# A change to a kernel

A Trainium2 kernel in Tile. Each change is traced through the code before it is run; then its result is given, and at the end why.

## The kernel

This version passes the check below. Parts that the changes do not touch are left out, as marked.

~~~python
import math
from contextlib import ExitStack
import concourse.bass as bass
import concourse.tile as tile
from concourse import mybir
from concourse.masks import make_identity
from concourse._compat import with_exitstack
F32 = mybir.dt.float32
FR = mybir.dt.float32r
AF = mybir.ActivationFunctionType
ALU = mybir.AluOpType
AX = mybir.AxisListType
PSUM = bass.MemoryType.PSUM
DRAM = bass.MemoryType.DRAM
P = 128
D = 512
NC = D // P
H = 16
HD = 32
FEAT = 128
TB = 512
NT = TB // P
E = 8
TOPK = 6
F = 256
NF = F // P
LN_EPS = 1e-5
Z_EPS = 1e-8
LAG = 3
SC = 4
GROUP = 2
# ... lines 32 to 58 left out
):
    nc = tc.nc
    tokens = x.shape[0]
    nblk = tokens // TB
    bpb = nblk // batches
    keys = ctx_t.shape[1] // batches
    const = ctx.enter_context(tc.tile_pool(name="const", bufs=1))
    big = ctx.enter_context(tc.tile_pool(name="big", bufs=17))
    work = ctx.enter_context(tc.tile_pool(name="work", bufs=4))
    small = ctx.enter_context(tc.tile_pool(name="small", bufs=4))
    ps = ctx.enter_context(tc.tile_pool(name="ps", bufs=8 - SC, space=PSUM))
    sc = ctx.enter_context(tc.tile_pool(name="sc", bufs=SC, space=PSUM))
    dram = ctx.enter_context(tc.tile_pool(name="dram", bufs=1, space=DRAM))
    summed_up = ctx.enter_context(ExitStack())
    rows = ctx.enter_context(ExitStack())
    rowp = rows.enter_context(tc.tile_pool(name="rowp", bufs=1, side="right"))
    kvp = summed_up.enter_context(tc.tile_pool(name="kvp", bufs=4, side="right"))
    attending = ctx.enter_context(ExitStack())
    early = attending.enter_context(tc.tile_pool(name="early", bufs=5))
    ident = const.tile([P, P], F32, name="ident")
    make_identity(nc, ident)
    power = const.tile([P, 1], F32, name="power")
    nc.gpsimd.memset(power, -0.5)
    ones = const.tile([P, HD], F32, name="ones")
    nc.gpsimd.memset(ones, 1.0)
    def chunked(w):
        return w.rearrange("(c p) n -> p c n", p=P)
    def bank(name):
        return ps.tile([P, 512], F32, tag="ps", name=name)
    def eight(shape, dtype, name):
        return big.tile(shape, dtype, tag="b8", name=name)
    def half(name, dtype=F32):
        return work.tile([P, 512], dtype, tag="kp", name=name, bufs=9)
    def pair_of(name, n=TB):
        return work.tile([P, 2, n], FR, tag="hl", name=name, bufs=4)
    def tile_of(d, b, t):
        at = b * TB + t * P
        return d[at : at + P, :]
    def load_row(d, name):
        row = rowp.tile([P, D], F32, tag="row", name=name)
        nc.sync.dma_start(out=row, in_=d.to_broadcast([P, D]))
        return row
    def low(dst, src, hi, eng=None):
        (eng or nc.vector).tensor_tensor(dst, src, hi.bitcast(F32), ALU.subtract)
    def load_weight(w, name):
        raw = eight([P, NC, w.shape[1]], F32, f"raw_{name}")
        for k in range(NC):
            nc.sync.dma_start(out=raw[:, k], in_=w[k * P : (k + 1) * P, :])
        return [raw[:, k] for k in range(NC)]
# ... lines 108 to 121 left out
    TERMS = ((0, 0), (1, 0), (0, 1))
    def product(dst, pairs):
        todo = [(a[i], b[j]) for a, b in pairs for i, j in TERMS]
        for n, (a, b) in enumerate(todo):
            nc.tensor.matmul(dst, lhsT=a, rhs=b, start=n == 0, stop=n == len(todo) - 1)
            yield
    def project(dst, w, col, src):
        return product(
            dst,
            [
                (
                    (w[0][:, k, col : col + P], w[1][:, k, col : col + P]),
                    (src[0][:, k, :], src[1][:, k, :]),
                )
                for k in range(NC)
            ],
        )
    def times(dst, src, t, w):
        rows = slice(t * P, (t + 1) * P)
        return product(
            dst,
            [
                ((src[0][:, k, rows], src[1][:, k, rows]), (w[0][:, k, :], w[1][:, k, :]))
                for k in range(w[0].shape[1])
            ],
        )
    class Dense:
        def __init__(self):
            self.waiting = []
            self.timed = []
        def add(self, *parts):
            self.waiting += parts
        def after(self, n, do):
            self.timed.append([n, do])
        def tick(self):
            for timer in self.timed:
                timer[0] -= 1
            due = [t for t in self.timed if t[0] <= 0]
            self.timed = [t for t in self.timed if t[0] > 0]
            for _, do in due:
                do()
        def fill(self, n=None):
            while (self.waiting or self.timed) and (n is None or n > 0):
                if self.waiting:
                    try:
                        next(self.waiting[0])
                    except StopIteration:
                        self.waiting.pop(0)
                        continue
                self.tick()
                n = n and n - 1
        def run(self):
            while self.waiting:
                self.fill(1)
        def until(self, made, key):
            while key not in made:
                self.fill(1)
    dense = Dense()
    class Columns:
        first = True
        def batch(self):
            self.first = True
        def matmul(self, *args, **kw):
            ins = nc.tensor.matmul(*args, **kw)
            tc.keep_in_program_order(ins)
    columns = Columns()
    def fl(k, f):
        return int((k + 1) * f + 1e-6) - int(k * f + 1e-6)
    def normalize(xs, name, xn=None, pinned=False):
        xn = xs if xn is None else xn
        st = small.tile([P, 6], F32, tag="st", name=f"st_{name}")
        mv = small.tile([P, 2], F32, tag="mv", name=f"mv_{name}")
        sd = small.tile([P, 1], F32, tag="sd", name=f"sd_{name}")
        rs = small.tile([P, 1], F32, tag="rs", name=f"rs_{name}")
# ... lines 196 to 204 left out
    def transposed(xn, xt, t, name):
        pt = ps.tile([P, NC, P], F32, tag="ps", name=f"pt_{name}")
        for c in range(NC):
            nc.tensor.transpose(pt[:, c, :], xn[:, c * P : (c + 1) * P], ident)
        rows = slice(t * P, (t + 1) * P)
        nc.scalar.copy(xt[0][:, :, rows], pt)
        low(xt[1][:, :, rows], pt, xt[0][:, :, rows])
    def layernorm(d, b, at, xts, name, loaded=None):
        made = {}
        def values(t):
            if t == 0:
                xts[b] = new_xt(f"{name}{b}")
            tile = load_tile(d, at, t, f"{name}{b}_") if loaded is None else loaded[:, t]
            made[t] = normalize(tile, f"{name}{b}_{t}")
            yield from ()
        def turn(t):
            transposed(made.pop(t), xts[b], t, f"{name}{b}_{t}")
            yield
            yield
        return [values(t) for t in range(NT)], [turn(t) for t in range(NT)]
    def new_xt(name):
        return [eight([P, NC, TB], FR, f"{n}_{name}") for n in ("xh", "xl")]
    def load_block(d, name):
        whole = eight([P, NT, D], F32, name)
        nc.gpsimd.dma_start(out=whole, in_=d.rearrange("(t p) d -> p t d", p=P))
        return whole
    def load_tile(d, b, t, name):
        xs = work.tile([P, D], F32, tag="xs", name=f"xs{name}{b}_{t}", bufs=5)
        nc.sync.dma_start(out=xs, in_=tile_of(d, b, t))
        return xs
    def stack(dst, d, parts=(0, 1, 0)):
        for r, part in enumerate(parts):
            nc.sync.dma_start(
                out=dst[r * HD : (r + 1) * HD].bitcast(F32),
                in_=d[part].rearrange("(h d) n -> d h n", d=HD),
            )
    def store_pair(d, hl):
        nc.sync.dma_start(out=d.rearrange("r p n -> p r n"), in_=hl.bitcast(F32))
    open_early = [True]
    def out_tile(name, src, dst, row, parts, w):
        if open_early:
            xs = early.tile([P, D], F32, tag="eq", name=f"xr_{name}")
        else:
            xs = work.tile([P, D], F32, tag="xs", name=f"xr_{name}", bufs=5)
        nc.sync.dma_start(out=xs, in_=src)
        nc.gpsimd.tensor_tensor(xs, xs, row, ALU.add)
        po = bank(f"po_{name}")
        yield from product(po, [(part, (w[0][:, c, :], w[1][:, c, :])) for c, part in enumerate(parts)])
        nc.vector.tensor_tensor(xs, xs, po, ALU.add)
        dense.after(8, lambda: nc.sync.dma_start(out=dst, in_=xs))
    x1 = [dram.tile([TB, D], F32, name=f"x1_{b}") for b in range(nblk)]
    x2 = [dram.tile([TB, D], F32, name=f"x2_{b}") for b in range(nblk)]
# ... lines 257 to 266 left out
    for t in range(NT):
        pt = ps.tile([P, NC, P], F32, tag="ps", name=f"pt_a0_{t}")
# ... lines 269 to 285 left out
    qd = [[dram.tile([2, P, TB], F32, name=f"qd{b}_{c}") for c in range(NC)] for b in range(nblk)]
    stks, vas, kps = {}, {}, {}
    def to_heads(hl, d, src):
        nc.scalar.copy(hl[:, 0], src)
        low(hl[:, 1], src, hl[:, 0])
        store_pair(d, hl)
    def features(src, name, e=None):
        e = half(f"e_{name}") if e is None else e
        nc.scalar.activation(e, src, AF.Relu, scale=-1.0)
        nc.scalar.activation(e, e, AF.Exp, scale=-1.0)
        nc.vector.scalar_tensor_tensor(e, src, 0.0, e, ALU.max, ALU.add)
        return e
    def key_chunk(b, c):
        pk = bank(f"pk{b}_{c}")
        yield from project(pk, wk, c * P, xts[b])
        kd = dram.tile([2, P, TB], F32, tag=f"kd{c}", name=f"kd{b}_{c}", bufs=2)
        to_heads(pair_of(f"khl{b}_{c}"), kd, pk)
        def read():
            stks[b, c] = eight([3 * HD, 4, TB], FR, f"kst{b}_{c}")
            stack(stks[b, c], kd)
        dense.after(8, read)
    def value_tile(b, t):
        if t == 0:
            vas[b] = eight([P, NT, D], F32, f"va{b}")
        pv = bank(f"pv{b}_{t}")
        yield from times(pv, xts[b], t, wv)
        nc.scalar.copy(vas[b][:, t], pv)
    def query_chunk(b, c):
        pq = bank(f"pq{b}_{c}")
        yield from project(pq, wq, c * P, xts[b])
        to_heads(pair_of(f"qhl{b}_{c}"), qd[b][c], pq)
    def key_features(b, c, t):
        if (b % bpb, c, t) == (0, 0, 0):
            bt = b // bpb
            kaccs.append(eight([P, H * FEAT], F32, f"kacc{bt}"))
            nc.gpsimd.memset(kaccs[bt], 0.0)
        rows = slice(t * P, (t + 1) * P)
        pp = sc.tile([P, 4, FEAT], F32, tag="sc", name=f"pp{b}_{c}_{t}")
        for h in range(4):
            head = slice((4 * c + h) * FEAT, (4 * c + h + 1) * FEAT)
            nc.tensor.matmul(
                pp[:, h], lhsT=stks[b, c][:, h, rows], rhs=pst[:, head], start=True, stop=True
            )
        kp = features(pp.rearrange("p h f -> p (h f)"), f"k{b}_{c}_{t}")
        acc = kaccs[b // bpb][:, c * 512 : (c + 1) * 512]
        nc.gpsimd.tensor_tensor(acc, acc, kp, ALU.add)
        kps[b, c, t] = kp
    def key_values(b, c, t):
        bt = b // bpb
        if len(pkvs) == bt:
            pkvs.append(ps.tile([P, NC, FEAT], F32, tag="ps", name=f"pkv{bt}"))
            made_kv.append(0)
        kp = kps.pop((b, c, t))
        for h in range(4):
            col = (4 * c + h) * HD
            columns.matmul(
                pkvs[bt][h * HD : (h + 1) * HD, c, :],
                lhsT=vas[b][:, t, col : col + HD],
                rhs=kp[:, h * FEAT : (h + 1) * FEAT],
                start=made_kv[bt] == 0,
                stop=b % bpb == bpb - 1 and t == NT - 1,
                skip_group_check=True,
            )
        made_kv[bt] += 1
        if made_kv[bt] == bpb * NC * NT:
            summary(bt)
    def summary(bt):
        kvt = work.tile([P, NC, FEAT], F32, tag="kp", name=f"kvt{bt}", bufs=9)
        nc.vector.tensor_copy(kvt, pkvs[bt])
        pt = ps.tile([P, NC, P], F32, tag="ps", name=f"ptkv{bt}")
        for c in range(NC):
            nc.tensor.transpose(pt[:, c, :], kvt[:, c, :], ident)
        kvs.append(kvp.tile([P, H, HD], F32, tag="kv", name=f"kv{bt}"))
        nc.vector.tensor_copy(
            kvs[bt].rearrange("p h d -> p (h d)"), pt.rearrange("p c n -> p (c n)")
        )
        ksz = kvp.tile([P, NC, 4, HD], F32, tag="kv", name=f"ksz{bt}")
        nc.gpsimd.memset(ksz, 0.0)
        kszs.append(ksz)
        pks = bank(f"pks{bt}")
        for c in range(NC):
            nc.tensor.matmul(
                pks[c * HD : (c + 1) * HD, :],
                lhsT=ones,
                rhs=kaccs[bt][:, c * 512 : (c + 1) * 512],
                start=True,
                stop=True,
            )
        ks = half(f"ks{bt}")
        nc.vector.tensor_copy(ks, pks)
        dense.fill(0)
        pt = ps.tile([P, 4, P], F32, tag="ps", name=f"ptks{bt}")
        for h in range(4):
            nc.tensor.transpose(pt[:, h, :], ks[:, h * FEAT : (h + 1) * FEAT], ident)
        for c in range(NC):
            nc.vector.tensor_copy(ksz[:, c, :, c : c + 1], pt[:, :, c * HD : c * HD + 1])
    for b in range(nblk):
        ln, tr = layernorm(x, b + 1, b + 1, xts, "a") if b + 1 < nblk else ([], [])
        dense.add(key_chunk(b, 0), value_tile(b, 0), value_tile(b, 1), key_chunk(b, 1))
        dense.add(value_tile(b, 2), *ln[:1], value_tile(b, 3), *ln[1:2], key_chunk(b, 2), *ln[2:3])
        dense.add(*tr[:1], query_chunk(b, 0), *ln[3:], *tr[1:2], key_chunk(b, 3))
        dense.add(*tr[2:3], query_chunk(b, 1), *tr[3:], query_chunk(b, 2), query_chunk(b, 3))
    qsts, qps, pds, nums, numd, zrs, zds, ats = {}, {}, {}, {}, {}, {}, {}, {}
    def load_queries(b, c):
        qsts[b, c] = eight([3 * HD, 4, TB], FR, f"qst{b}_{c}")
        stack(qsts[b, c], qd[b][c])
    def query_features(b, c, h):
        head = slice((4 * c + h) * FEAT, (4 * c + h + 1) * FEAT)
        pp = sc.tile([P, TB], F32, tag="sc", name=f"pqp{b}_{c}_{h}")
        nc.tensor.matmul(pp, lhsT=pst[:, head], rhs=qsts[b, c][:, h, :], start=True, stop=True)
        e = None
        if b < bpb and h:
            e = early.tile([P, TB], F32, tag="eq", name=f"eq{b}_{c}_{h}")
        qps[b, c, h] = features(pp, f"q{b}_{c}_{h}", e)
    def numerators(b, c):
        if c == 0:
            if b < bpb:
                numd[b] = dram.tile([P, NC, TB], F32, name=f"numd{b}")
            else:
                nums[b] = eight([P, NC, TB], F32, f"num{b}")
        pn = bank(f"pn{b}_{c}")
        for h in (3, 2, 1, 0):
            columns.matmul(
                pn[h * HD : (h + 1) * HD, :],
                lhsT=kvs[b // bpb][:, 4 * c + h, :],
                rhs=qps[b, c, h],
                start=True,
                stop=True,
            )
        if b < bpb:
            num = half(f"num{b}_{c}")
            nc.vector.tensor_copy(num, pn)
            dense.after(8, lambda: nc.sync.dma_start(out=numd[b][:, c], in_=num))
        else:
            nc.vector.tensor_copy(nums[b][:, c], pn)
    def denominators(b, c):
        if c == 0:
            pds[b] = bank(f"pd{b}")
        for h in range(4):
            columns.matmul(
                pds[b][h * HD : (h + 1) * HD, :],
                lhsT=kszs[b // bpb][:, c, h, :],
                rhs=qps.pop((b, c, h)),
                start=c == 0,
                stop=c == NC - 1,
                skip_group_check=True,
            )
        if c == NC - 1:
            reciprocals(b, pds.pop(b))
    def reciprocals(b, pd):
        den = half(f"den{b}")
        nc.vector.tensor_scalar(den, pd, Z_EPS, None, ALU.add)
        dd = dram.tile([4, NC, TB], F32, name=f"dd{b}")
        for h in range(4):
            nc.sync.dma_start(out=dd[h], in_=den[h * HD : h * HD + NC, :])
        z = small.tile([P, H * TB // P], F32, tag="z", name=f"z{b}", bufs=1)
        flat = "h c n -> (h c n)"
        zd = dram.tile([4, NC, TB], F32, name=f"zd{b}")
        def turned():
            nc.sync.dma_start(out=z, in_=dd.rearrange(flat).rearrange("(p n) -> p n", p=P))
        def stored():
            tc.keep_in_program_order(nc.vector.reciprocal(z, z))
            nc.sync.dma_start(out=zd.rearrange(flat).rearrange("(p n) -> p n", p=P), in_=z)
        dense.after(10, turned)
        dense.after(60 if b < bpb - 1 else 26 if b < nblk - 1 else 24, stored)
        zds[b] = zd
    def load_numerators(b):
        nums[b] = eight([P, NC, TB], F32, f"num{b}")
        nc.gpsimd.dma_start(out=nums[b], in_=numd[b])
    def load_reciprocals(b, c):
        two = pair_of(f"zr{b}_{c}").bitcast(F32)
        for h in range(4):
            nc.sync.dma_start(
                out=two[h * HD : (h + 1) * HD],
                in_=zds[b][h : h + 1, c : c + 2].to_broadcast([HD, 2, TB]),
            )
        for i in range(2):
            zrs[b, c + i] = two[:, i]
    def attended(b, c):
        if c == 0:
            ats[b] = [eight([P, NC, TB], FR, f"at{b}_{i}") for i in range(2)]
        at = nums[b][:, c]
        nc.gpsimd.tensor_tensor(at, at, zrs.pop((b, c)), ALU.mult)
        nc.scalar.copy(ats[b][0][:, c], at)
        low(ats[b][1][:, c], at, ats[b][0][:, c])
    def attention_out(b, t):
        if not 0 <= b < nblk:
            return
        rows = slice(t * P, (t + 1) * P)
        hi, lo = ats[b]
        parts = [(hi[:, c, rows], lo[:, c, rows]) for c in range(NC)]
        yield from out_tile(f"a{b}_{t}", tile_of(x, b, t), tile_of(x1[b], 0, t), bout, parts, wout)
    def attention_outs(b):
        return [attention_out(b, t) for t in range(NT)]
    scale = 1.0 / math.sqrt(HD)
    heads_rows = 4 * keys
    nj = -(-heads_rows // P)
    pairs = []
    for h in range(4):
        for j in range(nj):
            first, last = max(h * keys, j * P), min((h + 1) * keys, (j + 1) * P)
            if first < last:
                pairs.append((h, j, first - j * P, last - j * P, first - h * keys))
    order = sorted(range(len(pairs)), key=lambda i: ([p[0] for p in pairs[:i]].count(pairs[i][0]), i))
    nkeys = batches * keys
    bq_sb = const.tile([P, NC], F32, name="bq_sb")
    bk_sb = const.tile([P, NC], F32, name="bk_sb")
    nc.sync.dma_start(out=bq_sb, in_=bq)
    nc.sync.dma_start(out=bk_sb, in_=bk)
    ckd = [dram.tile([2, P, nkeys], F32, name=f"ckd{c}") for c in range(NC)]
    vd = [dram.tile([keys, D], F32, name=f"vd{bt}") for bt in range(batches)]
    ct = []
    def context_load():
        craw = eight([P, NC, nkeys], F32, "craw")
        nc.sync.dma_start(out=craw, in_=chunked(ctx_t))
        for i in range(2):
            ct.append(eight([P, NC, nkeys], FR, f"ct{i}"))
        nc.scalar.copy(ct[0], craw)
        low(ct[1], craw, ct[0], nc.gpsimd)
    def context_key(c, w):
        pk = bank(f"xpk{c}")[:, :nkeys]
        yield from project(pk, w, c * P, ct)
        kf = half(f"kf{c}")[:, :nkeys]
        nc.vector.tensor_scalar(kf, pk, bk_sb[:, c : c + 1], scale, ALU.add, ALU.mult)
        hl = pair_of(f"xkhl{c}", nkeys)
        nc.scalar.copy(hl[:, 0], kf)
        low(hl[:, 1], kf, hl[:, 0])
        store_pair(ckd[c], hl)
    def context_value(bt, first, w, row):
        n = min(P, keys - first)
        at = bt * keys + first
        pv = bank(f"xpv{bt}_{first}")
        yield from product(
            pv[:n, :],
            [
                (
                    (ct[0][:, k, at : at + n], ct[1][:, k, at : at + n]),
                    (w[0][:, k, :], w[1][:, k, :]),
                )
                for k in range(NC)
            ],
        )
        v = half(f"v{bt}_{first}")
        nc.vector.tensor_tensor(v[:n], pv[:n, :], row[:n], ALU.add)
        nc.sync.dma_start(out=vd[bt][first : first + n], in_=v[:n])
    ksts, vbds = {}, {}
    def load_keys(bt, c):
        ksts[bt, c] = res.tile([3 * HD, 4, keys], FR, tag="keys", name=f"xkst{bt}_{c}", bufs=4)
        for r, part in enumerate((0, 0, 1)):
            nc.gpsimd.dma_start(
                out=ksts[bt, c][r * HD : (r + 1) * HD].bitcast(F32),
                in_=ckd[c][part].rearrange("(h d) n -> d h n", d=HD)[
                    :, :, bt * keys : (bt + 1) * keys
                ],
            )
    def load_values(bt):
        vbd = vbp.tile([P, NC, len(pairs), HD], F32, tag="vbd", name=f"vbd{bt}")
        nc.gpsimd.memset(vbd, 0.0)
        for i, (h, _, r0, r1, key) in enumerate(pairs):
            nc.sync.dma_start(
                out=vbd[r0:r1, :, i, :],
                in_=vd[bt][key : key + r1 - r0].rearrange("k (c h d) -> k c h d", c=NC, h=4)[
                    :, :, h, :
                ],
            )
        vbds[bt] = vbd
    qts, xsts, es, atts, cxs, xs1 = {}, {}, {}, {}, {}, {}
    def cross_query(b, c):
        if b >= nblk:
            return
        pq = bank(f"xpq{b}_{c}")
        yield from project(pq, xwq, c * P, qts[b])
        hl = pair_of(f"xhl{b}_{c}")
        bias = bq_sb[:, c : c + 1]
        nc.scalar.activation(hl[:, 0], pq, AF.Identity, bias=bias)
        nc.vector.scalar_tensor_tensor(
            hl[:, 1], pq, bias, hl[:, 0].bitcast(F32), ALU.add, ALU.subtract
        )
        d = dram.tile([2, P, TB], F32, tag=f"xqd{c}", name=f"xqd{b}_{c}", bufs=2)
        store_pair(d, hl)
        def read():
            xsts[b, c] = eight([3 * HD, 4, TB], FR, f"xst{b}_{c}")
            stack(xsts[b, c], d)
        dense.after(30 if b > 1 else 18, read)
    def scores(b, c, t):
        name = f"{b}_{c}_{t}"
        bt = b // bpb
        nb = small.tile([P, 4], F32, tag="nb", name=f"nb{name}")
        sm = small.tile([P, 4], F32, tag="sm", name=f"sm{name}")
        e = work.tile([P, 4, keys], F32, tag="kp", name=f"xe{name}", bufs=9)
        for g in range(2):
            two = slice(2 * g, 2 * g + 2)
            psc = sc.tile([P, 2, keys], F32, tag="sc", name=f"psc{name}_{g}")
            for i in range(2):
                h = 2 * g + i
                nc.tensor.matmul(
                    psc[:, i],
                    lhsT=xsts[b, c][:, h, t * P : (t + 1) * P],
                    rhs=ksts[bt, c][:, h, :],
                    start=True,
                    stop=True,
                )
            nc.vector.tensor_reduce(nb[:, two], psc, AX.X, ALU.max, negate=True)
            for i in range(2):
                h = 2 * g + i
                nc.scalar.activation(
                    e[:, h, :], psc[:, i], AF.Exp, bias=nb[:, h : h + 1],
                    accum_out=sm[:, h : h + 1],
                )
        nc.vector.reciprocal(sm, sm)
        nc.gpsimd.tensor_tensor(e, e, sm.unsqueeze(2).to_broadcast([P, 4, keys]), ALU.mult)
        es[b, c, t] = e.rearrange("p h k -> p (h k)")
    def turn(b, c, t):
        whole = nj - 1
        left = heads_rows - whole * P
        if t == 0:
            atts[b, c] = (
                eight([P, whole, TB], F32, f"att{b}_{c}"),
                half(f"rest{b}_{c}"),
                ps.tile([P, NT, P], F32, tag="ps", name=f"tail{b}_{c}"),
            )
        e = es.pop((b, c, t))
        att, rest, tail = atts[b, c]
        pt = ps.tile([P, whole, P], F32, tag="ps", name=f"xpt{b}_{c}_{t}")
        for j in range(whole):
# ... lines 611 to 618 left out
    def values(b, c):
        if c == 0:
            cxs[b] = [eight([P, NC, TB], FR, f"cx{b}_{i}") for i in range(2)]
        att, rest, _ = atts.pop((b, c))
        pc = bank(f"pc{b}_{c}")
        seen = [0] * 4
        for i in order:
# ... lines 626 to 628 left out
            nc.tensor.matmul(
                pc[h * HD : (h + 1) * HD, :],
                lhsT=vbds[b // bpb][:n, c, i, :],
                rhs=att[:, j, :] if j < nj - 1 else rest[:n],
                start=seen[h] == 0,
# ... lines 634 to 639 left out
    def cross_out(b, t):
        if b < 0:
            return
        hi, lo = cxs[b]
        rows = slice(t * P, (t + 1) * P)
        parts = [(hi[:, c, rows], lo[:, c, rows]) for c in range(NC)]
        yield from out_tile(f"x{b}_{t}", tile_of(x1[b], 0, t), tile_of(x2[b], 0, t), bor, parts, xwo)
# ... lines 647 to 650 left out
    rw = const.tile([P, NC, HD], F32, name="rw")
    nc.gpsimd.memset(rw, 0.0)
    nc.sync.dma_start(out=rw[:, :, :E], in_=chunked(router_w))
    before = const.tile([P, E, E], F32, name="before")
# ... lines 655 to 665 left out
    xn2 = {b: dram.tile([TB, D], F32, name=f"xn2_{b}") for b in range(GROUP, nblk)}
    def expert_ahead(b):
        made = {}
        def values(t):
            if b < GROUP:
                made[t] = normalize(load_tile(x2[b], 0, t, f"f{b}_"), f"f{b}_{t}")
            else:
                made[t] = load_tile(xn2[b], 0, t, f"f{b}_")
            yield from ()
        def turn(t):
            if t == 0:
                raws[b] = eight([P, NC, TB], F32, f"xt{b}")
            pt = sc.tile([P, NC, P], F32, tag="sc", name=f"ptf{b}_{t}")
            xn = made.pop(t)
            for c in range(NC):
                nc.tensor.transpose(pt[:, c, :], xn[:, c * P : (c + 1) * P], ident)
            nc.scalar.copy(raws[b][:, :, t * P : (t + 1) * P], pt)
            yield
            yield
            if t == NT - 1 and b > 1 and b % GROUP == GROUP - 1:
                dense.after(16, lambda: route(b - b % GROUP))
        return [values(t) for t in range(NT)], [turn(t) for t in range(NT)]
    def normalize_ahead(b, t):
        xs = normalize(load_tile(x2[b], 0, t, f"n{b}_"), f"n{b}_{t}")
        dense.after(8, lambda: nc.sync.dma_start(out=tile_of(xn2[b], 0, t), in_=xs))
        yield from ()
    def route(b):
        ls = []
        for j in range(GROUP):
            pl = sc.tile([P, TB], F32, tag="sc", name=f"pl{b + j}")
# ... lines 696 to 705 left out
            nc.scalar.copy(ls[j], pl)
        dense.after(14, lambda: turn_scores(b, ls))
    def turn_scores(b, ls):
        lg = little("lg", b)
        for j in range(GROUP):
            pr = sc.tile([P, NT, NC, HD], F32, tag="sc", name=f"pr{b + j}")
# ... lines 712 to 721 left out
        m = small.tile([P, GROUP * NT], F32, tag="m", name=f"m{b}", bufs=1)
# ... lines 723 to 725 left out
        nc.scalar.activation(s, s, AF.Exp)
        dense.after(14, lambda: rank(b, s, m))
    wide = [P, GROUP * NT, E]
    def little(tag, b):
        return small.tile(wide, F32, tag=tag, name=f"{tag}{b}", bufs=1)
    def rank(b, s, m):
        two = small.tile(wide, F32, tag="gates", bufs=2, name=f"gates{b}")
# ... lines 733 to 746 left out
        def chosen():
            nc.vector.tensor_reduce(rk, gt, AX.X, ALU.add)
            nc.vector.scalar_tensor_tensor(two, rk, float(TOPK), s, ALU.is_lt, ALU.mult)
            for j in range(GROUP):
                gates[b + j] = two[:, j * NT : (j + 1) * NT]
                if b >= GROUP:
                    dense.after(14 + 14 * j, lambda at=b + j: store_gates(at))
        dense.after(14, chosen)
    gated = {g: dram.tile([E, GROUP, TB], F32, name=f"gated{g}") for g in range(GROUP, nblk, GROUP)}
    def store_gates(b):
        pgt = sc.tile([P, NT, P], F32, tag="sc", name=f"pgt{b}")
        for t in range(NT):
            nc.tensor.transpose(pgt[:E, t, :], gates[b][:, t, :], ident)
        gt = half(f"gt{b}")
        nc.scalar.copy(gt[:E], pgt[:E].rearrange("e t n -> e (t n)"))
        g = b - b % GROUP
        nc.sync.dma_start(out=gated[g][:, b - g, :], in_=gt[:E])
# ... lines 764 to 766 left out
    NP = 7
    KH = NC // 2
    quarter = [P, 2, KH, P]
    DH = D // 2
    LAST = len(todo3) - 1
    wdl = dram.tile([P, 2, NF, D], F32, name="wdl")
    ORDER = (0, 1, 5, 6, 2, 3, 4)
    wds = [dram.tile([P, NP, 2, DH], F32, name=f"wds{u}") for u in range(len(units))]
    wqs = [
        [dram.tile([P, 2, 2, 2, KH, P], F32, name=f"wqs{u}_{j}") for j in range(4)]
# ... lines 777 to 780 left out
    def load_unit(n):
# ... lines 782 to 787 left out
        if n:
            rawd = late.tile([P, NF, D], F32, tag="rd", name=f"rd{n}", bufs=1)
# ... lines 790 to 793 left out
    def summed(a, b, op, name, shape, eager):
        s = half(name)
        s = s.rearrange("p (g k n) -> p g k n", g=2, k=KH) if len(shape) == 4 else s
        if eager:
            nc.vector.tensor_tensor(s, a, b, op)
        else:
            held(nc.gpsimd.tensor_tensor(s, a, b, op))
        return s
    def prepare(n, j):
# ... lines 803 to 813 left out
        else:
# ... lines 815 to 829 left out
            else:
                ops = [summed(a[0][1], sums.pop(n)[1], ALU.subtract, f"s4_{n}", quarter, not n)]
            for o, src in enumerate(ops):
                nc.scalar.copy(pair[:, o, 0], src)
                low(pair[:, o, 1], src, pair[:, o, 0], nc.gpsimd if n and o else nc.vector)
            many = len(ops)
            dense.after(
                8,
                lambda: nc.sync.dma_start(out=wqs[u][j][:, :many], in_=pair[:, :many].bitcast(F32)),
            )
        if j == 2 and n < len(units):
# ... lines 841 to 844 left out
            def store():
                for s, (h, f) in ((0, (0, 0)), (1, (0, 1)), (4, (1, 1))):
                    nc.sync.dma_start(
                        out=wds[u][:, ORDER.index(s)],
                        in_=wd[:, :, f, h * DH : (h + 1) * DH].bitcast(F32),
                    )
            dense.after(12, store)
            if u == todo3[LAST][1]:
                dense.after(12, lambda: nc.sync.dma_start(out=wdl, in_=wd.bitcast(F32)))
        yield from ()
    def down_sums(n):
        rawd = wraw.pop(n)[1]
        a = [[rawd[:, f, h * DH : (h + 1) * DH] for f in range(NF)] for h in range(2)]
        one, two = (half(f"ds{n}_{i}").rearrange("p (s n) -> p s n", s=2) for i in range(2))
        def total(dst, x, y, op):
            nc.gpsimd.tensor_tensor(dst, x, y, op)
# ... lines 861 to 868 left out
        def store():
            for i in range(2):
                at = 2 + 2 * i
                nc.sync.dma_start(out=wds[n][:, at : at + 2], in_=pair[:, i].bitcast(F32))
        dense.after(10, store)
        yield from ()
    t2s = {}
# ... lines 876 to 892 left out
    def tokens_part(g, s):
        lo, hi = slice(0, KH), slice(KH, NC)
        xop = xops[g, s] = eight([P, 2, KH, TB], FR, f"xo{g}_{s}")
        if s == 2:
            src = t2s.pop(g)
        else:
            src = raws[g + (s in (3, 6))][:, hi if s in (1, 4, 6) else lo]
        nc.scalar.copy(xop[:, 0], src)
        low(xop[:, 1], src, xop[:, 0])
        yield from ()
    def tokens_parts(g, parts):
        return [
            token_difference(g, "abcd".index(x)) if x in "abcd" else tokens_part(g, int(x))
            for x in parts
        ]
    def products(n):
        g = todo3[n][0][0]
        banks, s1, u2, u3 = [None] * 2, [None] * 2, [None] * 2, [None] * 2
        def part(s):
            w, xop = wops.pop((n, s)), xops[g, s]
            first = s in (0, 2, 5)
            for i in range(2):
# ... lines 915 to 947 left out
    def activated(n, i, f, dst, gate, up):
        nc.scalar.activation(dst, gate, AF.Silu)
        nc.vector.tensor_tensor(dst, dst, up, ALU.mult)
        if len(units) <= n < LAST:
            hidden(n, i, f, dst)
            return
        pair = pair_of(f"hp{n}_{i}_{f}")
        nc.scalar.copy(pair[:, 0], dst)
        low(pair[:, 1], dst, pair[:, 0], nc.gpsimd if i else nc.vector)
        hts[n, i, f] = pair[:, 0], pair[:, 1]
    hraw, hops, grows, dops, sumaccs = {}, {}, {}, {}, {}
    def load_gates(n):
        if len(units) <= n < len(todo3) and units[todo3[n][1]][3] is not None:
            group, e = todo3[n]
            grows[n] = []
            for j in range(GROUP):
                row = work.tile([P, TB], F32, tag="xs", name=f"gr{n}_{j}", bufs=5)
                nc.sync.dma_start(
                    out=row, in_=gated[group[0]][e : e + 1, j, :].to_broadcast([P, TB])
                )
                grows[n].append(row)
    def split(dst, src, eng):
        nc.scalar.copy(dst[0], src)
        low(dst[1], src, dst[0], eng)
    def hidden(n, i, f, h):
# ... lines 973 to 975 left out
        if (f, i) != (0, 1):
# ... lines 977 to 980 left out
            return
        b11, b12, b21, b22 = (hraw.pop((n, f, i)) for f, i in ((0, 0), (0, 1), (1, 0), (1, 1)))
        eng = [nc.vector if k in [] else nc.gpsimd for k in range(4)]
        eng[0].tensor_tensor(b11, b12, b11, ALU.subtract)
# ... lines 985 to 993 left out
    def load_down(n, half):
        if n == LAST:
            wdown[n] = eight([P, 2, NF, D], FR, f"wd{n}")
            nc.sync.dma_start(out=wdown[n].bitcast(F32), in_=wdl)
            return
        d = eight([P, 4 - half, 2, DH], FR, f"wdo{n}_{half}")
        nc.sync.dma_start(
            out=d.bitcast(F32), in_=wds[todo3[n][1]][:, 4 * half : min(NP, 4 * half + 4)]
        )
        for k in range(4 - half):
            dops[n, ORDER[4 * half + k]] = d[:, k]
    def down_products(n):
# ... lines 1006 to 1008 left out
        def part(s):
            if s == 0 and u == 0:
                for j in range(2):
                    sumaccs[g, j] = late.tile([P, 2, 2, TB], F32, tag="acc", name=f"sum{g}_{j}", bufs=2)
                sumaccs[g] = late.tile([P, 2, TB], F32, tag="rd", name=f"sum{g}", bufs=1)
            w, t = dops.pop((n, s)), hops.pop((n, s))
            new = s in (0, 5, 2)
            for i in range(2):
                if new:
                    banks[i] = sc.tile([P, TB], F32, tag="sc", name=f"pf{n}_{s}_{i}")
# ... lines 1019 to 1045 left out
    def finished(g, j):
        b = g + j
        xb = []
        def part(t):
# ... lines 1050 to 1052 left out
            pt = sc.tile([P, NC, P], F32, tag="sc", name=f"pto{b}_{t}")
# ... lines 1054 to 1066 left out
    def load_accs(group):
        for b in group:
            accs[b] = late.tile([P, NT, D], F32, tag="acc", name=f"acc{b}", bufs=2)
            for t in range(NT):
                nc.sync.dma_start(out=accs[b][:, t, :], in_=tile_of(x2[b], 0, t))
        yield from ()
    def down(n, i):
        group, u = todo3[n]
        b = group[i]
        e = units[u][3]
        wd = wdown[n]
        pairs = [hts.pop((n, i, f)) for f in range(NF)]
        for t in range(NT):
            rows = slice(t * P, (t + 1) * P)
            pf = sc.tile([P, D], F32, tag="sc", name=f"pf{u}_{b}_{t}")
            yield from product(
                pf,
                [
                    ((s[0][:, rows], s[1][:, rows]), (wd[:, 0, f, :], wd[:, 1, f, :]))
                    for f, s in enumerate(pairs)
                ],
            )
            acc = accs[b][:, t, :]
            if e is None:
                nc.vector.tensor_tensor(acc, acc, pf, ALU.add)
            else:
                nc.vector.scalar_tensor_tensor(
                    acc, pf, gates[b][:, t, e : e + 1], acc, ALU.mult, ALU.add
                )
            if u == len(units) - 1:
                nc.sync.dma_start(out=tile_of(out, b, t), in_=acc)
    todo = []
    chunks = [(b, c) for b in range(nblk) for c in range(NC)]
    shift = 2
    per = NC * NT
    def query_step(m):
        at, h = divmod(m, 4)
        if at < bpb * NC:
            if h == 0 and at + 1 < bpb * NC:
                load_queries(*chunks[at + 1])
            query_features(*chunks[at], h)
    def sums_step(m):
        columns.batch()
        ready = len(todo) if m >= (nblk - bpb) * per - shift else len(todo) - LAG + 1
        for i in reversed(range(ready)):
            key_values(*todo.pop(i))
        at, h = divmod(m, 4)
        if m >= 0 and at and h == 3:
            numerators(*chunks[at - 1])
            denominators(*chunks[at - 1])
    for n in range(nblk * per):
        b, c, t = n // per, n // NT % NC, n % NT
        dense.fill(58 if n == 0 else fl(n, 9.25) if n < 32 else fl(n, 9.5))
        if (b, c, t) == (nblk - 1, 0, 0):
            context_load()
        if (b, c, t) == (nblk - 1, 1, 0):
            xwk = split_weight(wk_t, "xwk")
            dense.add(*(context_key(i, xwk) for i in range(NC)))
        if (b, c, t) == (nblk - 1, 2, 0):
            xwv = split_weight(wv_t, "xwv")
            bvr = half("bvr")
            nc.sync.dma_start(out=bvr, in_=bv.to_broadcast([P, D]))
            for bt in range(batches):
                dense.add(*(context_value(bt, at, xwv, bvr) for at in range(0, keys, P)))
        if (b, c, t) == (nblk - 1, 3, 0):
            load_numerators(0)
            load_reciprocals(0, 0)
            bout = load_row(b_out, "bout")
        dense.until(stks, (b, c))
        key_features(b, c, t)
        todo.append((b, c, t))
        m = n - bpb * per - shift
        if m == -4:
            load_queries(0, 0)
        if m >= 0:
            query_step(m)
        if n % 2 and len(todo) > LAG:
            sums_step(m)
    for m in range((nblk - bpb) * per - shift, (nblk - bpb) * per + NT):
        dense.fill(5)
        query_step(m)
        if m % 2:
            sums_step(m)
        if m % 4 == 1:
            load_queries(*chunks[bpb * NC])
    wout = split_weight(w_out, "wout")
    steps = chunks[bpb * NC :]
    ahead = {n: ((n - 1) // 2, (n - 1) % 2 * 2) for n in range(1, 13)}
    for n in range(len(steps) + 1):
        if n < len(steps):
            b, c = steps[n]
            if n + 1 < len(steps):
                load_queries(*steps[n + 1])
        if n + 1 in ahead:
            load_reciprocals(*ahead[n + 1])
        if n >= len(steps) - 1:
            load_reciprocals(nblk - 2, 2 * (n - len(steps) + 1))
        if n == len(steps) - 1:
            ln, tr = layernorm(x1[1], 1, 0, qts, "x")
            dense.add(*ln[:3])
            ln = ln[3:]
        if n == 7:
            ln, tr = layernorm(x1[0], 0, 0, qts, "x")
            dense.add(*ln[:3])
            ln = ln[3:]
        if n == 8:
            dense.add(*tr[:1], *ln, *tr[1:])
        if n == 11:
            dense.add(*(cross_query(0, i) for i in range(NC)))
        for i in range(2):
            if n < len(steps):
                query_features(b, c, 2 * i)
                query_features(b, c, 2 * i + 1)
            dense.fill(fl(2 * n + i, 13 if n < 12 else 14))
            if n in ahead:
                attended(ahead[n][0], ahead[n][1] + i)
                if ahead[n][1] and i:
                    whole = ahead[n][0]
                    if whole < nblk - 2:
                        dense.add(*attention_outs(whole))
                    if whole + 1 < bpb:
                        load_numerators(whole + 1)
            if n and i:
                columns.batch()
                numerators(*steps[n - 1])
                denominators(*steps[n - 1])
        if n == 10:
            xwq = split_weight(wq_t, "xwq")
        if n == 11:
            open_early.clear()
            attending.close()
            res = attending.enter_context(tc.tile_pool(name="res", bufs=1))
            for i in range(NC):
                load_keys(0, i)
    summed_up.close()
    vbp = attending.enter_context(tc.tile_pool(name="vbp", bufs=1, side="right"))
    steps = [(b, c, t) for b in range(nblk) for c in range(NC) for t in range(NT)]
    for n in range(len(steps) + LAG + 1):
        if n < len(steps):
            b, c, t = steps[n]
            k = NT * c + t
            dense.until(xsts, (b, c))
            scores(b, c, t)
            if b == 0:
                if k == 0:
                    load_values(0)
                if k < 2:
                    attended(nblk - 2, 2 * k)
                    attended(nblk - 2, 2 * k + 1)
                if k in (NC - 1 + 0, NC + 1 + 0):
                    load_reciprocals(nblk - 1, k - 0 - NC + 1)
                if NC + 0 <= k < 2 * NC + 0:
                    attended(nblk - 1, k - NC - 0)
                if k == 8:
                    bor = load_row(bo, "bor")
                    xwo = split_weight(wo_t, "xwo")
            if b == 0 and k == 0:
                outs = [[attention_out(nblk - i, t) for t in range(NT)] for i in (2, 1)]
                new = [cross_query(1, i) for i in range(NC)]
                kinds = {"L": ln, "a": outs[0], "T": tr, "b": outs[1], "q": new}
                dense.add(*(kinds[x].pop(0) for x in "TLTTTqaqaaaqbqbbb"))
            if k == LAG + 0 and b:
                outs = [cross_out(b - 1, i) for i in range(NT)]
                new = [cross_query(b + 1, i) for i in range(NC)]
                if b + 1 < nblk:
                    ln, tr = layernorm(x1[b + 1], b + 1, 0, qts, "x", xs1.pop(b + 1))
                    kinds = {"L": ln, "o": outs, "T": tr, "q": new}
                    dense.add(*(kinds[x].pop(0) for x in "LLLoTLTTToqoqoqq"))
                else:
                    dense.add(outs[0], tr[0], ln[3], outs[1], *tr[1:])
            if b == nblk - 1 and k == 1:
                ln, tr = expert_ahead(0)
                dense.add(*ln[:3])
                load_unit(0)
            if b == nblk - 1 and k == 9:
                ln, tr = expert_ahead(1)
                ready = products(0)
                dense.add(prepare(0, 0), *ln[:3], tokens_part(0, 0), tokens_part(0, 1))
                dense.add(tr[0], ready[0], ln[3], *tr[1:], ready[1], *outs[2:])
            dense.fill(fl(k, 9.5 if b == 0 else 7.75 if b < nblk - 1 else 5.5))
            if k == 8 and b + 2 < nblk:
                xs1[b + 2] = load_block(x1[b + 2], f"x1_{b + 2}")
            if b % bpb == bpb - 1 and b + 1 < nblk and c > 0 and t == 1:
                load_keys(b // bpb + 1, c - 1)
            if b % bpb == 0 and b and k == 0:
                load_keys(b // bpb, NC - 1)
        if LAG <= n < len(steps) + LAG:
            turn(*steps[n - LAG])
        if n > LAG:
            b, c, t = steps[n - LAG - 1]
            if t == NT - 1:
                values(b, c)
                if c == NC - 1 and (b + 1) % bpb == 0 and b + 1 < nblk:
                    load_values((b + 1) // bpb)
    def routed(b):
        route(b)
        yield from ()
    outs = [cross_out(nblk - 1, t) for t in range(NT)]
    dense.add(outs[0], routed(0), outs[1], prepare(0, 1), *tokens_parts(0, "abc2"), outs[2])
    dense.add(*tokens_parts(0, "d3"), outs[3], ready[2])
    dense.fill()
    attending.close()
    rows.close()
    late = ctx.enter_context(tc.tile_pool(name="late", bufs=2))
    uses = []
    for n in range(len(units), len(todo3) + 1):
        before_it = n - 1 >= len(units)
        if n < len(todo3):
            uses.append((n, "w", 0))
        if before_it:
            uses.append((n, "d", 0))
        if n < len(todo3):
            uses += [(n, "w", 1), (n, "w", 2)]
        if before_it and n <= LAST:
            uses.append((n, "d", 1))
        if n < len(todo3):
            uses.append((n, "w", 3))
    loaded = [0]
    def load_until(n, kind, j, more):
        if (n, kind, j) not in uses:
            return
        upto = min(uses.index((n, kind, j)) + 1 + more, len(uses))
        while loaded[0] < upto:
            m, k, i = uses[loaded[0]]
            loaded[0] += 1
            if k == "w":
                yield from prepare(m, i)
            else:
                load_down(m - 1, i)
        yield from ()
    places = [
        {1: "0", 3: "a1", 4: "b", 5: "c2d", 7: "3", 8: "4", 9: "5", 10: "6"},
        {1: "0", 2: "1", 3: "abc2", 4: "d3", 5: "4", 6: "5", 7: "6"},
    ]
    MORE = 3
    for n, (group, u) in enumerate(todo3):
        early_group = n < len(units)
        g = group[0]
        more = group[-1] + 1 < nblk
        ahead = [[], []]
        if u == len(units) - 2 and more:
            ahead = [expert_ahead(b) for b in range(group[-1] + 1, group[-1] + 3)]
        parts = products(n) if n else ready
        downs = [[] for _ in range(NP)]
        if n > len(units):
            downs = [[d] for d in down_products(n - 1)]
        if u == 1 and n > len(units) + 1:
            f0, f1 = finished(g - GROUP, 0), finished(g - GROUP, 1)
            downs[0] = f0[:2] + downs[0] + f0[2:]
            downs[1] = f1[:2] + downs[1] + f1[2:]
        if n == LAST:
            f0, f1 = finished(g, 0), finished(g, 1)
            d = downs
            downs = [d[0], d[1], d[2], d[3] + d[4], d[5] + d[6], f0, f1]
        for s, part in enumerate(parts):
            if not early_group:
                if s % 2 == 0:
                    dense.add(load_until(n, "w", s // 2, MORE))
            if n or s > 2:
                dense.add(part)
            if not early_group:
                if s in (0, 4):
                    dense.add(load_until(n, "d", s // 4, MORE))
                dense.add(*downs[s])
            if u == len(units) - 1 and more and s in places[early_group]:
                dense.add(*tokens_parts(group[-1] + 1, places[early_group][s]))
            if u == 0 and n and NP + s in places[n == len(units)]:
                dense.add(*tokens_parts(g, places[n == len(units)][NP + s]))
            if not n and s == 0:
                dense.add(prepare(0, 2), *(tokens_part(0, i) for i in (4, 5, 6)), prepare(0, 3))
            if not n and s == 5:
                dense.add(down_sums(0))
            if s == 1 and n and n <= len(units):
                dense.add(down(n - 1, 1))
            if s == 1 and not n:
                dense.add(load_accs(group))
            at = u - 1 if s == 3 else NT + 2 if s == 6 and u == 5 else -1
            at += s == 3 and u > 6
            if more and 0 <= at < GROUP * NT and u < len(units) - 2:
                dense.add(normalize_ahead(group[-1] + 1 + at // NT, at % NT))
            if ahead[0]:
                (ln, tr), (ln2, tr2) = ahead
                todo = (ln, [], tr[:2], tr[2:] + ln2, [], tr2[:2], tr2[2:])
                dense.add(*todo[s])
            if s % 2 and n + 1 < len(units):
                dense.add(prepare(n + 1, s // 2))
            if s == 5 and n + 1 == len(units):
                dense.add(load_until(n + 1, "w", 0, MORE))
        if n + 1 < len(units):
            dense.add(prepare(n + 1, 3), down_sums(n + 1))
        if early_group:
            dense.add(down(n, 0))
        if not n:
            load_unit(1)
        dense.run()
        load_gates(n + 1)
        load_unit(n + 2)
    dense.add(load_until(LAST + 1, "d", 0, 0), down(LAST, 0), down(LAST, 1))
    dense.fill()
def kernel(
    x,
    ctx_1024,
    L0_attn_w_qkv,
    L0_attn_proj_matrix,
    L0_attn_w_out,
    L0_attn_b_out,
    L0_xattn_Wq,
    L0_xattn_bq,
    L0_xattn_Wk,
    L0_xattn_bk,
    L0_xattn_Wv,
    L0_xattn_bv,
    L0_xattn_Wo,
    L0_xattn_bo,
    L0_ffn_router_w,
    L0_ffn_w_gate,
    L0_ffn_w_up,
    L0_ffn_w_down,
    L0_ffn_ws_gate,
    L0_ffn_ws_up,
    L0_ffn_ws_down,
):
# ... lines 1389 to 1391 left out
    def arr(a):
        return np.ascontiguousarray(np.asarray(a))
    def transposed(a):
        return np.ascontiguousarray(np.asarray(a).T)
# ... lines 1396 to 1422 left out
    for name, a in given.items():
        arrays[f"in_{name}"] = a
        aps[name] = nc.dram_tensor(f"in_{name}", a.shape, F32, kind="ExternalInput").ap()
    out = nc.dram_tensor("out_0", (batches * seq, d), F32, kind="ExternalOutput").ap()
# ... lines 1427 to 1431 left out
~~~

## The check

Each version is built for the chip and then run in the instruction-level simulator with its race detector on. The run must end, and the outputs must be finite and agree with the reference within bounds. A version can fail by a data race, a semaphore race, a deadlock, NaN or inf, wrong values, a read of memory that it has not written, or a refusal by the build. The simulator fills memory that was never written with NaN and refuses most reads of bytes that still belong to an earlier tile. Tile gives a tile its slot at its first write; tiles of one tag take their slots in the order in which the code first writes them, while other ready work may be reordered; a deadlock over slots is found when the kernel is built.

## Change 1, to the kernel above

~~~diff
--- before.py
+++ after.py
@@ -447,7 +447,7 @@
             tc.keep_in_program_order(nc.vector.reciprocal(z, z))
             nc.sync.dma_start(out=zd.rearrange(flat).rearrange("(p n) -> p n", p=P), in_=z)
         dense.after(10, turned)
-        dense.after(60 if b < bpb - 1 else 26 if b < nblk - 1 else 24, stored)
+        dense.after(26 if b < nblk - 1 else 24, stored)
         zds[b] = zd
     def load_numerators(b):
         nums[b] = eight([P, NC, TB], F32, f"num{b}")
~~~

### Trace

1. One hunk, in `reciprocals`. The delay of the timer for `stored` goes from 60 ticks to 26 for b < bpb-1, and other blocks keep 26 or 24. It touches the trace position of `nc.vector.reciprocal(z, z)` and of the store to DRAM tile `zd{b}`, both on `z` (pool `small`, tag "z", bufs=1). No shape, bank, pool size or operand changes.

2. Sizes: the input shapes are in lines left out. The key `ahead` covers n = 1..12, blocks 0..5, and blocks `nblk - 2` and `nblk - 1` are handled apart, so nblk = 8. The fill test `n < 32` does not fix bpb, and two batches give bpb = 4, per = 16. The affected blocks are then b = 0, 1, 2.

3. When is `reciprocals(b)` traced? In `sums_step`, `at, h = divmod(m, 4)`, and `denominators(*chunks[at - 1])` runs when h == 3. Block b ends at chunk 4b+3, so at = 4b+4 and m = 16b+19. With m = n - 64 - 2, n = m+66. Block 0: m = 19, n = 85. Block 1: m = 35, n = 101. Block 2: m = 51, n = 117. Block 3: m = 67, in the tail loop over 62..67, unchanged at 26. All n are odd, as `if n % 2` requires.

4. Does `stored` still follow `turned` in the trace? Both timers are set in the same call, `dense.after(10, turned)` and `dense.after(26, stored)`, and `tick` decrements all timers together. `turned` fires at tick 10 and `stored` at tick 26. The DMA `out=z` is therefore traced 16 ticks before the reciprocal reads `z`. Tile orders the read after that write through the tile's history. Blocks 3 to 6 use the same pair, and the arithmetic alone settles the order.

5. Single slot of tag "z": does z{b+1} get written before z{b} is read for the last time? z{b+1} is first written 10 ticks after `reciprocals(b+1)`, 16 loop trips later. At about 9.5 ticks a trip that is some 150 ticks for b = 0 and 1, and some 125 for b = 2, whose last six trips are in the tail loop at 5 ticks each. `fill` also ticks on timers alone (`while (self.waiting or self.timed)`). The last read of z{b}, the store to `zd`, now comes 34 ticks earlier, so the slot is freed sooner than before and the margin grows.

6. Readers of `zd`: `load_reciprocals(0, 0)` at (nblk-1, 3, 0), n = 124, reads zds[0], stored near n = 88. Blocks 1 and 2 are read in the next loop through `ahead[n + 1]`. zd2 was stored near n = 117+7 = 124 and is now stored near n = 120. Each write moves earlier and each read stays, so every read still follows its writer in the trace.

7. Neighbours on VectorE. The reciprocal is pinned by `tc.keep_in_program_order`, as are the `columns.matmul` instructions. It waits for a chain: `denominators` matmuls, `tensor_scalar(den, pd, ...)`, four DMAs into `dd`, then the DMA into `z`. All of these are traced earlier. Can the chain depend on something pinned later? The slot of `den` (tag "kp", bufs=9) is taken in trace order, at a position the change does not move. Kp tiles live at that point are released by `key_values`, `denominators` and `numd` stores. A pinned `key_values` traced between tick 26 and tick 60 (about trips n+3 to n+6) used to come before the reciprocal and now comes after it.

8. Could `den` need a slot that only such a matmul frees? Entries pending in `todo` at `den` number LAG-1 = 2, and the next `sums_step`, two trips later at about 19 ticks, consumes them. That is before tick 26 fires, in the fill of trip n+3 (19 + 9 or 10 ≥ 26). The one qps tile on "kp" per chunk (h = 0) for chunk `at` is consumed four trips later. Live kp tiles at `den` are 2 kps, 1 qps, `num` and `den`, five of nine, plus `bvr` from n = 120, after the affected calls. The slot is obtained without any later instruction, so no cycle forms.

9. Side effect on the fill. `fill(n)` consumes one `waiting` item per tick regardless of timers, so matmul positions stay the same. When `waiting` is empty and no timer is left, the loop stops early, which only ends ticking when nothing is pending. `until(stks, ...)` relies on its own `after(8, read)` timers, which are untouched.

10. Weighing. No certain fault was found. The riskiest new access is the earlier pinned `reciprocal(z, z)`. It is closed by `dense.after(10, turned)` firing first and by its producers all being traced earlier with free slots. The remaining risk is a build deadlock from the scheduler's ordering, and no cycle for it was found. The likely cost is a VectorE stall on DMA latency. The forecast is a pass.

Verdict before the run: it passes the check (chance of passing: 91 in 100).

### Result

The version passed the check.

## Why change 1 passed

A near version produced NaN or inf:

~~~text
NonfiniteError: zd5_6066 has 32768 nan elements, 100%
~~~

From that version to this one:

~~~diff
--- before.py
+++ after.py
@@ -448,5 +448,5 @@
             nc.sync.dma_start(out=zd.rearrange(flat).rearrange("(p n) -> p n", p=P), in_=z)
         dense.after(10, turned)
-        dense.after(60 if b < bpb - 1 else 40 if b < nblk - 1 else 24, stored)
+        dense.after(26 if b < nblk - 1 else 24, stored)
         zds[b] = zd
     def load_numerators(b):
@@ -1225,5 +1225,5 @@
                 new = [cross_query(1, i) for i in range(NC)]
                 kinds = {"L": ln, "a": outs[0], "T": tr, "b": outs[1], "q": new}
-                dense.add(*(kinds[x].pop(0) for x in "TLTTTqaaaaqqqbbbb"))
+                dense.add(*(kinds[x].pop(0) for x in "TLTTTqaqaaaqbqbbb"))
             if k == LAG + 0 and b:
                 outs = [cross_out(b - 1, i) for i in range(NT)]
~~~

The rule comes from the code. `zds[b] = zd` is set as soon as `reciprocals` runs, but `zd` is written only when the timer fires `stored`. `load_reciprocals(b, c)` is traced at a fixed loop position and never calls `dense.until`. A read traced before the store has no writer to wait for, so the tick count must run out first.

The change shortens the delay for b < bpb-1 from 60 to 26, so those stores move away from their readers. `dense.after(10, turned)` still fires first.

The tight place is block 5, assuming nblk = 8 and bpb = 4, which are not printed. `reciprocals(5)` is traced at n = 8, i = 1, after that trip's fills. `load_reciprocals(5, 0)` comes from `ahead[11]` at the top of n = 10. Only trip 9's two fills lie between them, 13 + 13 = 26 ticks. `26 if b < nblk - 1` fits with no tick to spare.

The near version had 40 there, so the load was traced before the store: "zd5_6066 has 32768 nan elements, 100%". On a chip (not run) that load would likely return stale DRAM.

Blocks 0 to 2 tolerated 60 because their readers come later. Block 2 stores near n = 124 and is read only in the next loop.

The trace in hindsight. The forecast was right. Step 6 decided it: the writes for blocks 0 to 2 move earlier while the reads stay. Steps 4 and 5 closed the order on `z`.



Steps 2 and 3 rested on a guess, nblk = 8 and bpb = 4, since the shapes are left out. Step 8's live count of "kp" tiles was an estimate. The pass settles the build deadlock doubt of steps 7 and 10.

The trace never counted ticks for the unchanged blocks, so it missed that block 5 has exactly 26 ticks before its reader.

To carry over. When a `dense.after` delay on a store changes, count for every block the `fill` ticks between setting the timer and the fixed place where the reader is traced, and check that the tile's own load timer still fires first.
